# Two transformer layers with attention and routed expert feed-forward networks

A Trainium2 kernel in raw Bass, and a series of changes to it. Each change is traced through the code, then its result is given.

The kernel takes four sequences of 512 tokens through two layers, with one `Fori` loop per engine and semaphores alone ordering the engines. In layer 1 the vector engine turns the routing into weights `WT`; the sync engine writes them to `d_w` and spreads two rows per expert over 128 partitions with `spread(e)`. For each expert the Pool engine scales `XT` into `XS`, the tensor engine makes two products in the banks of `expert_banks(e)`, the scalar and vector engines turn them into `C3` and `HE`, and a third product in `B_O` is weighted and added to `YT`. The first `WINDOW` experts run ahead of attention pass 1, which finds row maxima in 44 score groups over three banks from `B_S` up; the next ones are interleaved with it by `PASS1_AT`. Pass 2 recomputes the scores with the maxima subtracted, and `pv1_group` multiplies the exponentials by `VP` in `B_PV`.

## The inputs

The reference program's inputs, by name, type and shape:

~~~text
L0_attn_hidden_states: float32 [4, 512, 128]
L0_attn_Wq: float32 [128, 128]
L0_attn_bq: float32 [128]
L0_attn_Wk: float32 [128, 128]
L0_attn_bk: float32 [128]
L0_attn_Wv: float32 [128, 128]
L0_attn_bv: float32 [128]
L0_attn_Wo: float32 [128, 128]
L0_attn_bo: float32 [128]
L0_attn_rel_emb: float32 [257, 8]
L0_attn_M: float32 [16, 8, 8]
L0_attn_z: float32 [16, 8]
L0_attn_gate_alpha: float32 []
L0_ffn_gate_w: float32 [128, 8]
L0_ffn_ew1: float32 [8, 128, 256]
L0_ffn_ew2: float32 [8, 128, 256]
L0_ffn_ew3: float32 [8, 256, 128]
L0_ffn_sw1: float32 [128, 256]
L0_ffn_sw2: float32 [128, 256]
L0_ffn_sw3: float32 [256, 128]
L1_attn_Wq_amp: float32 [128, 128]
L1_attn_Wk_amp: float32 [128, 128]
L1_attn_Wq_phi: float32 [128, 128]
L1_attn_Wk_phi: float32 [128, 128]
L1_attn_Wv: float32 [128, 128]
L1_attn_Wo: float32 [128, 128]
L1_attn_score_log_scale: float32 [16]
L1_ffn_gate_w: float32 [8, 128]
L1_ffn_w1: float32 [8, 128, 128]
L1_ffn_b1: float32 [8, 128]
L1_ffn_w2: float32 [8, 128, 128]
L1_ffn_b2: float32 [8, 128]
L1_ffn_w3: float32 [8, 128, 128]
L1_ffn_b3: float32 [8, 128]
L1_ffn_sw1: float32 [256, 128]
L1_ffn_sw2: float32 [256, 128]
L1_ffn_sw3: float32 [128, 256]
~~~

## The kernel

This version passes the check below. Parts that the changes do not touch are left out, as marked.

~~~python
from contextlib import ExitStack
from math import log, pi, sqrt
import numpy as np
import concourse.bass as bass
from concourse import mybir
F32 = mybir.dt.float32
BF16 = mybir.dt.bfloat16
ALU = mybir.AluOpType
ACT = mybir.ActivationFunctionType
AX = mybir.AxisListType
P = 128
B, S, D = 4, 512, 128
H, HD = 16, 8
T = S // P
E = 8
F0 = 256
HID = 128
REL = 128
NQ = 32
UQ = 64
NU = S // UQ
G2 = UQ // NQ
SLOTS = 6
ROWS = 2 * SLOTS * HD
Q_RUNS = ((0, 3), (3, 2), (5, 1))
K_RUNS = ((0, 3, 0), (3, 2, 1), (5, 1, 2))
RING = 14
TILE = H * UQ
NEG = -1e30
LN_EPS = 1e-5
X_GROUPS = (range(T - 1), range(T - 1, T))
B_H, B_U, B_O, B_PV, B_MISC, B_S = 0, 1, 2, 3, 4, 5
NSB = 3
AMP_BANK = (B_S + 2, B_MISC)
COLS_A = [("WqT", D), ("WkT", D), ("WvT", D), ("gate0", E), ("MZ", D + H), ("ident", P), ("idx", E),
          ("bq", 1), ("bk", 1), ("e_near", 1), ("e_far", 1), ("alpha", 1), ("sls", 1), ("halfpi", 1),
          ("b1", E), ("b2", E), ("b3", E), ("mean8", P), ("maskn", P), ("maskt", P), ("bo", D), ("bv", D),
          ("WoT", D), ("sw1", F0), ("sw2", F0), ("sw3", 2 * D)]
COLS_B = [("ew1", E * F0), ("ew2", E * F0), ("ew3", E * 2 * D)]
COLS_C = [("Wqa", D), ("Wka", D), ("Wqp", D), ("Wkp", D), ("Wv1", D), ("WoT1", D), ("gate1", E),
          ("tw1", E * HID), ("tw2", E * D), ("tw3", E * HID), ("tsw1", F0), ("tsw2", F0), ("tsw3", 2 * D)]
def ffn_banks(s):
    return (B_S + 2, B_MISC) if s < FFN_BEFORE and s % 2 else (B_H, B_U)
def expert_banks(e):
    return (B_S, B_S + 1) if e < WINDOW and e % 2 else (B_H, B_U)
def offsets(cols):
    at, out = 0, {}
    for name, n in cols:
        out[name] = (at, n)
        at += n
    return out, at
OFF_A, NA = offsets(COLS_A)
OFF_B, NB = offsets(COLS_B)
OFF_C, NC = offsets(COLS_C)
SLOTS0 = NU * T
AT_MAX, AT_SUB, AT_EXP, AT_PV, AT_EVAC = 4, 7, 8, 9, 12
AT_NATURAL, AT_BACK, AT_OUT = 17, 18, 19
NSLOT0 = (NU - 2) * T + AT_OUT + 1
FFN_BEFORE = 10
ORDER1 = (1, 0)
PASS1_AT = {3: (3, 7, 10, 12), 4: (15, 19, 22, 24), 5: (28, 32, 35, 37)}
MID = 6
PASS2_AT = {7: (1, 3, 5)}
WINDOW = 3
FFN_AT = {4: 10, 8: 11, 12: 12, 17: 13, 21: 14, 25: 15, 29: 16, 33: 17}
FFN_LAST = 33
AT_MIX = FFN_LAST + 5
def program(nc, x, wa, wb, wc, etab, out):
    ctx = ExitStack()
    with ctx:
        def sb(name, shape, dt=F32):
            return ctx.enter_context(nc.sbuf_tensor(name, shape, dt))
        def sem(name):
            s = ctx.enter_context(nc.semaphore(name))
            return s
        of_layer = ([], [])
        def sem0(name):
            s = sem(name)
            of_layer[0].append(s)
            return s
        def sem1(name):
            s = sem(name)
            of_layer[1].append(s)
            return s
        WA = sb("WA", [P, NA])
        WB = sb("WB", [P, NB])
        WC = sb("WC", [P, NC])
        def w(name, a=0, n=None):
            for off, t in ((OFF_A, WA), (OFF_B, WB), (OFF_C, WC)):
                if name in off:
                    at, width = off[name]
                    return t[:, at + a:at + a + (width if n is None else n)]
        ET = sb("ET", [P, 4 * P], BF16)
        QBD = sb("QBD", [P, H // 2, 2, S], BF16)
        KS = sb("KS", [P, 2, H // 2, S], BF16)
        QR = sb("QR", [P, H, S], BF16)
        KL = KS[:, :, :, :].rearrange("p a b s -> p (a b) s")
        QL = QR
        VP = sb("VP", [P, T, H, 32])
        RG = sb("RG", [P, RING * TILE])
        MB = sb("MB", [P, 2, TILE])
        X = sb("X", [P, T, D])
        XN = sb("XN", [P, T, D])
        XT = sb("XT", [P, S])
        G = sb("G", [P, T, D])
        TH = sb("TH", [P, S])
        AA = sb("AA", [P, S])
        HH = sb("HH", [P, 2, 2, S])
        ACC = sb("ACC", [P, T, D])
        SS = sb("SS", [P, T, D])
# ... lines 111 to 113 left out
        NM = sb("NM", [H * T, P])
        NR = sb("NR", [H * T, P])
        NMP = sb("NMP", [H * T, 3, P], BF16)
        CTX = sb("CTX", [P, 2, P])
        RDN = sb("RDN", [P, 4 * H])
        CN = sb("CN", [P, D])
        CT = sb("CT", [P, P])
        GBV = sb("GBV", [P, D])
        IDB = sb("IDB", [P, P], BF16)
        MKN = sb("MKN", [P, P], BF16)
        MKT = sb("MKT", [P, P], BF16)
# ... lines 125 to 133 left out
        WMK = sb("WMK", [P, T, 2 * E])
        WT = SS[0:2 * E, :, :].rearrange("p t d -> p (t d)")
        hb1 = sb("hb1", [P, E])
        def region(at, n, dt=F32):
            v = RG[:, at:at + n]
            return v if dt is F32 else v.bitcast(dt)
        F3 = region(0, 3 * S).rearrange("p (a s) -> p a s", a=3)
        R3 = region(3 * S, 3 * S).rearrange("p (a s) -> p a s", a=3)
        PARTS = region(6 * S, 9 * S // 2, BF16).rearrange("p (a c s) -> p a c s", a=3, c=3)
        QEO = region(11 * S, 3 * S, BF16).rearrange("p (a c s) -> p a c s", a=2, c=3)
        QMIN, QEX, SG, QMAX = (region((14 + i) * S, S) for i in range(4))
        NAB, EX, U1, C1, LNU, TP, ATP, SQ, RT = (region(2 * S * i, 2 * S).rearrange("p (t s) -> p t s", t=2) for i in range(9))
        SI, CO = (region((22 + 2 * i) * S, 2 * S).rearrange("p (t s) -> p t s", t=2) for i in range(2))
# ... lines 147 to 149 left out
        PCOL = (0, 512, 896, 1152)
        PH = 1280
        PL = region(0, 2 * 4 * PH).rearrange("p (b j n) -> p b j n", b=2, j=4)
        CT1 = region(20 * S, 2 * S).rearrange("p (a s) -> p a s", a=2)
        CN1 = region(22 * S, S).rearrange("p (t d) -> p t d", t=T)
        CTT = region(23 * S, S)
        XZ = region(24 * S, S).rearrange("p (t d) -> p t d", t=T)
        XS = region(26 * S, 2 * S).rearrange("p (a s) -> p a s", a=2)
        YT = G[:, :, :].rearrange("p t d -> p (t d)")
        C3 = (HH[:, 0, 0, :], ACC[:, :, :].rearrange("p t d -> p (t d)"))
        HE = HH[:, 0, 1, :]
        CC = HH[:, 1, :, :]
        def spread_of(e):
            if 2 <= e < 6:
                return region((6 + 2 * e) * S, 2 * S).rearrange("p (a s) -> p a s", a=2)
            return MB[:, e % 2, :].rearrange("p (a s) -> p a s", a=2)
        PS = ctx.enter_context(nc.psum_tensor("PS", [P, 8, 512], F32))
        def bank(i, n=512, a=0):
            return PS[:, i, a:a + n]
        d_q = nc.dram_tensor("d_q", [3, HD, H, S], BF16).ap()
        d_k = nc.dram_tensor("d_k", [2, SLOTS, HD, H, S], BF16).ap()
        d_e = nc.dram_tensor("d_e", [6, HD, H, S], BF16).ap()
        d_m = nc.dram_tensor("d_m", [2, H * G2, NQ], F32).ap()
        d_c = nc.dram_tensor("d_c", [2, 3, 2, HD, H, S], BF16).ap()
        d_n = nc.dram_tensor("d_n", [3, H * T, P], BF16).ap()
        d_w = nc.dram_tensor("d_w", [2 * E, S], F32).ap()
        d_t = nc.dram_tensor("d_t", [3, 2 * HD, 4 * P], BF16).ap()
        s_wa, s_wb, s_wc, s_et, s_etd, s_etl = (sem(n) for n in ("wa_in", "wb_in", "wc_in", "etab_in", "etab_out", "etab_set"))
        s_pre_pool, s_pre_dve, s_gexp, s_etp = (sem(n) for n in ("pool_set", "dve_set", "gate_exp", "etab_parts"))
        x_first, first_norm = sem("x_first_in"), sem("first_norm")
# ... lines 180 to 198 left out
        qmax_ready, kf_ready, hi_ready, rest_ready, mid_ready, kparts_ready, gn_ready = (
            sem0(n) for n in ("qmax", "k_far", "hi_parts", "rests", "mid_parts", "k_far_parts", "global_scaled"))
        ga_ready = sem0("silu_tanh0")
        var1, rstd1, xn1, xt_ps1, xt1 = (sem0(n) for n in ("var1", "rstd1", "xn1", "xt_psum1", "xt1"))
        amp_ps, phi_ps, v_ps1, lg_ps1, tp_sb, v_set1, lg_read1 = (
            sem1(n) for n in ("amp_psum", "phi_psum", "v_psum1", "logits_psum1", "phase", "v_set1", "logits_read1"))
        ex_r, u_r, ln_r, amp_r, sq_r, msq_ps, rt_r, abs_r, cos_r, parts1, dc_out, l1_in = (
            sem1(n) for n in ("exp_abs", "one_plus", "ln", "amp", "amp_sq", "meansq_psum", "rms", "phase_abs",
                              "cos_sin", "parts1", "parts1_in_dram", "stacked1"))
        lge_r, lgx_r, wm_r, wt_ps, wt_r, dw_out, wb_in0, wb_in1, wb_in2, wb_in3, xs_r = (
            sem1(n) for n in ("l1_route_diff", "l1_route_exp", "weights1", "weights_psum", "weights_t", "weights_in_dram",
                              "expert_spread0", "expert_spread1", "expert_spread2", "expert_spread3", "xs"))
        wb_in = (wb_in0, wb_in1, wb_in2, wb_in3)
        hu1_ps, th1_r, h1_r, fo1_ps, y_c, y_add, yt_ps, yn_r = (
            sem1(n) for n in ("hu1_psum", "tanh1", "hh1", "ffn1_psum", "expert_term", "y_added", "y_psum", "y_used"))
        s1_ps, s1_max, nmt_ps, nm_r, dn_out, nm_in = (
            sem1(n) for n in ("s1_psum", "s1_maxed", "max1_transposed", "neg_max", "neg_max_in_dram", "neg_max_in"))
        s2_ps, p1_r, pv1, ctx1, nat1_ps, cn1, back1_ps, ctt_r, at1_ps, ga1, xo_r = (
            sem1(n) for n in ("s2_psum", "probs1", "pv1", "ctx1", "ctx1_natural", "ctx1_normed", "ctx1_back_psum",
                              "ctx1_back", "attn1_psum", "gelu_tanh1", "x_out"))
        cs_r = sem1("cos_sin_scaled")
        x_next, var_next, rstd_next, xn_next, xt_next_ps, xt_next = (
            sem1(n) for n in ("x_next_in", "var_next", "rstd_next", "xn_next", "xt_next_psum", "xt_next"))
        abz_r, hi1_r, rest1_r, mid1_r = (sem1(n) for n in ("amp_abs", "hi_parts1", "rests1", "mid_parts1"))
        c1_r, lnsq_r, dc_q, he_r, c3_r, c3m_r, sig1_r, y1_r = (
            sem1(n) for n in ("softplus_rest", "ln_meansq", "q_parts1_in_dram", "hidden1", "gate1_rows", "gate1_masked", "sigmoid1", "silu1"))
        def from_layer0_to_1(eng, b):
            eng.sem_inc(s_l0_ended, 1)
            eng.wait_ge(s_l1_cleared, b + 1)
            eng.nop(nofuse=True)
        def end_sequence(eng, b):
            eng.sem_inc(s_ended, 1)
            eng.wait_ge(s_ended, (b + 1) * 5)
            eng.nop(nofuse=True)
        block = ctx.enter_context(nc.Block())
        @block.sync
        def _(sp):
# ... lines 236 to 250 left out
            with sp.Fori(0, B) as b:
# ... lines 252 to 290 left out
                sp.wait_ge(sub_pool, 3 * NU)
                sp.wait_ge(s_l0_ended, (b + 1) * 4)
                sp.nop(nofuse=True)
                for s in of_layer[0]:
                    sp.sem_clear(s)
                sp.wait_ge(wt_r, 1)
                sp.dma_start(d_w, WT[:, :]).then_inc(dw_out, 16)
                sp.wait_ge(dw_out, 16)
                def spread(e):
                    if e >= 4:
                        sp.wait_ge(xs_r, e - 3)
                    if e >= 6:
                        sp.wait_ge(c3m_r, e - 5)
                        sp.wait_ge(xs_r, e - 5)
                    for a in range(2):
                        sp.dma_start(spread_of(e)[:, a, :], d_w[a * E + e:a * E + e + 1, :].to_broadcast([P, S])
                                     ).then_inc(wb_in[e % 4], 16)
                spread(0)
                spread(1)
                for n, t in enumerate(ORDER1):
                    sp.wait_ge(parts1, n + 1)
                    sp.dma_start(d_c[t].rearrange("c u d h s -> (d h) (c u) s"),
                                 PARTS1[:, t, :, :, :].rearrange("p c u s -> p (c u) s")).then_inc((dc_q, dc_out)[t], 16)
                sp.wait_ge(dc_out, 16)
                for first, n, part in K_RUNS:
                    r = 2 * first * HD
# ... lines 317 to 326 left out
                for e in range(4, E):
                    spread(e)
                sp.wait_ge(nm_r, 1)
                sp.dma_start(d_n.rearrange("c r n -> r c n"), NMP[:, :, :]).then_inc(dn_out, 16)
                sp.wait_ge(dn_out, 16)
# ... lines 332 to 337 left out
        def _(pool):
            nc.gpsimd.memset(QBD[:, :, :, :], 0.0).then_inc(s_pre_pool, 1)
            nc.gpsimd.memset(VP[:, :, :, :], 0.0).then_inc(s_pre_pool, 1)
            nc.gpsimd.memset(half[:, :], -0.5).then_inc(s_pre_pool, 1)
            pool.wait_ge(s_pre_pool, 3)
            v2 = VP[:, :, :, :].rearrange("p t (a two) c -> p (t a) two c", two=2)
            for two in range(2):
                nc.gpsimd.memset(v2[:, :, two, 16 + 8 * two:24 + 8 * two], 1.0).then_inc(s_pre_pool, 1)
            pool.wait_ge(s_pre_pool, 5)
            pool.wait_ge(first_norm, 1)
            nc.gpsimd.tensor_tensor(rs[:, :], ve[:, :], half[:, :], ALU.pow).then_inc(first_norm, 1)
            with pool.Fori(0, B) as b:
                nc.gpsimd.memset(QEO.rearrange("p a c s -> p (a c s)").bitcast(F32), 0.0).then_inc(qeo_zero, 1)
                pool.wait_ge(qeo_zero, 1)
                nc.gpsimd.memset(QR[ROWS:P, :, :].rearrange("p h s -> p (h s)").bitcast(F32), 0.0).then_inc(qr_zero, 1)
                pool.wait_ge(qr_zero, 1)
                pool.wait_ge(qk_sb, 2)
                nc.gpsimd.tensor_scalar(QMIN, F3[:, 0, :], 0.0, None, ALU.min).then_inc(qmin_ready, 1)
                nc.gpsimd.tensor_scalar(F3[:, 2, 0:S // 2], F3[:, 1, 0:S // 2], w("e_near"), None, ALU.add).then_inc(kf_ready, 1)
                nc.gpsimd.tensor_scalar(F3[:, 2, S // 2:S], F3[:, 1, S // 2:S], w("e_far"), None, ALU.add).then_inc(kf_ready, 1)
                pool.wait_ge(hi_ready, 3)
                nc.gpsimd.tensor_tensor(R3[:, 2, :], F3[:, 2, :], PARTS[:, 2, 0, :], ALU.subtract).then_inc(rest_ready, 1)
                pool.wait_ge(mid_ready, 2)
                nc.gpsimd.tensor_tensor(PARTS[:, 2, 2, :], R3[:, 2, :], PARTS[:, 2, 1, :], ALU.subtract).then_inc(kparts_ready, 1)
                nc.gpsimd.tensor_scalar(QMAX, F3[:, 0, :], 0.0, None, ALU.max).then_inc(qmax_ready, 1)
                pool.wait_ge(qexp_ready, 1)
                pool.wait_ge(qmax_ready, 1)
                nc.gpsimd.tensor_tensor(SG, QMAX, QEX, ALU.add).then_inc(sg_ready, 1)
                pool.wait_ge(gn_ready, 1)
                nc.gpsimd.tensor_tensor(G[:, :, :], G[:, :, :], GBV[:, None, :].to_broadcast([P, T, D]), ALU.add).then_inc(g_ready, 1)
                for u in range(NU):
                    pool.wait_ge(mb_in[u % 2], 16 * (u // 2 + 1))
                    for kb in range(1, T):
                        tile = region((T * u + kb) % RING * TILE, TILE)
                        pool.wait_ge(red_done, T * u + kb + 1)
                        nc.gpsimd.tensor_tensor(tile, tile, MB[:, u % 2, :], ALU.subtract).then_inc(sub_pool, 1)
                for n, tiles in enumerate(X_GROUPS):
                    a, z = tiles[0], tiles[-1] + 1
                    pool.wait_ge(var1, n + 1)
                    if n:
                        pool.wait_ge(rstd1, n)
                    nc.gpsimd.tensor_tensor(rs[:, a:z], ve[:, a:z], half[:, a:z], ALU.pow).then_inc(rstd1, 1)
                pool.wait_ge(xt1, 2)
                from_layer0_to_1(pool, b)
                def weighted(e):
                    pool.wait_ge(wb_in[e % 4], 32 * (e // 4 + 1))
                    if e >= 2:
                        pool.wait_ge(hu1_ps, 2 + e - 1)
                    nc.gpsimd.tensor_tensor(XS[:, e % 2, :], XT[:, :], spread_of(e)[:, 0, :], ALU.mult).then_inc(xs_r, 1)
                def added(e):
                    pool.wait_ge(y_c, e + 1)
                    if e:
                        pool.wait_ge(y_add, e)
                    nc.gpsimd.tensor_tensor(YT[:, :], YT[:, :], CC[:, e % 2, :], ALU.add).then_inc(y_add, 1)
                def masked(e):
                    pool.wait_ge(c3_r, e + 1)
                    nc.gpsimd.tensor_tensor(C3[e % 2], C3[e % 2], spread_of(e)[:, 1, :], ALU.mult).then_inc(c3m_r, 1)
                weighted(0)
                weighted(1)
# ... lines 397 to 402 left out
                added(E - 1)
                pool.wait_ge(var_next, 1)
                nc.gpsimd.tensor_tensor(rs[:, :], ve[:, :], half[:, :], ALU.pow).then_inc(rstd_next, 1)
                end_sequence(pool, b)
        @block.tensor
        def _(pe):
# ... lines 409 to 412 left out
            def transpose_tiles(done, src=XN, to=B_MISC):
                for t in range(T):
                    last = nc.tensor.transpose(bank(to, P, t * P), src[:, t, :], w("ident"))
                last.then_inc(done, 1)
            def transpose_group(n):
                pe.wait_ge(xn1, n + 1)
                for t in X_GROUPS[n]:
                    last = nc.tensor.transpose(bank(B_S + 2, P, t * P), XN[:, t, :], w("ident"))
                last.then_inc(xt_ps1, 1)
            def ffn_hidden(s):
                e, fi = s // 2, s % 2
                if s > FFN_BEFORE:
                    pe.wait_ge(hh_ready, s)
                elif s >= 2:
                    pe.wait_ge(hh_ready, s - 1)
                mm(bank(ffn_banks(s)[0]), w("sw1", fi * P, P) if e == 0 else w("ew1", (e - 1) * F0 + fi * P, P), XT[:, :],
                   start=True, stop=True)
            def ffn_gate(s):
                e, fi = s // 2, s % 2
                mm(bank(ffn_banks(s)[1]), w("sw2", fi * P, P) if e == 0 else w("ew2", (e - 1) * F0 + fi * P, P), XT[:, :],
                   start=True, stop=True).then_inc(hu_ps, 1)
# ... lines 434 to 446 left out
            def out_after(s):
                return s // 2 - 1 if s >= 2 and s % 2 == 0 else None
            def ffn_one(s):
                ffn_hidden(s)
                ffn_gate(s)
                if out_after(s) is not None:
                    ffn_out(out_after(s))
            def ffn_piece(i, second):
                if i in FFN_AT:
                    (ffn_gate if second else ffn_hidden)(FFN_AT[i])
                if i - 1 in FFN_AT and out_after(FFN_AT[i - 1]) is not None:
                    ffn_out(out_after(FFN_AT[i - 1]), range(2, T) if second else range(2))
                if i == FFN_LAST + 2 and second:
                    ffn_out(E)
# ... lines 461 to 484 left out
            def max_transpose(v):
                pe.wait_ge(m1_ready, v + 1)
                if v >= 4 and v % 2 == 0:
                    pe.wait_ge(ss_ready, (v - 4) // 2 + 1)
                elif v:
                    pe.wait_ge(m2_ready, v)
                nc.tensor.transpose(PS[0:H * G2, B_MISC, 0:P], M1[:, 0:H * G2], w("ident")).then_inc(mt_ps, 1)
# ... lines 492 to 506 left out
            def natural(c):
                pe.wait_ge(ctx_ready, 2 * c + 2)
                if c < T - 1:
                    pe.wait_ge(m2_ready, 2 * c + 4)
                else:
                    pe.wait_ge(ss_ready, c)
                for a in range(2):
                    last = nc.tensor.transpose(bank(B_MISC, P, a * P), CTX[:, a, :], w("ident"))
                last.then_inc(nat_ps, 1)
            def back(c):
                pe.wait_ge(cn_ready, c + 1)
                nc.tensor.transpose(bank(B_MISC, P), CN[:, :], w("ident")).then_inc(back_ps, 1)
            def attn_out(c):
                pe.wait_ge(ct_ready, c + 1)
                mm(bank(B_MISC, P), CT[:, :], w("WoT"), start=True, stop=True).then_inc(at_ps, 1)
            def ffn1_shared(s):
                pe.wait_ge(s_wc, 16)
                if s:
                    pe.wait_ge(h1_r, s)
                mm(bank(B_H), w("tsw1", s * P, P), XT[:, :], start=True, stop=True)
                mm(bank(B_U), w("tsw2", s * P, P), XT[:, :], start=True, stop=True).then_inc(hu1_ps, 1)
            def ffn1_shared_out():
                pe.wait_ge(h1_r, 2)
                pe.wait_ge(v_set1, 1)
                mm(bank(B_O), w("tsw3", 0, D), HH[:, 0, 0, :], start=True, stop=False)
                mm(bank(B_O), w("tsw3", D, D), HH[:, 0, 1, :], start=False, stop=True).then_inc(fo1_ps, 1)
            def expert1_in(e):
                pe.wait_ge(xs_r, e + 1)
                if e == 0:
                    pe.wait_ge(h1_r, 2)
                elif e == 1:
                    pe.wait_ge(lnsq_r, 2)
                else:
                    pe.wait_ge(he_r, e - 1 if e <= WINDOW else e)
                    pe.wait_ge(c3_r, e - 1 if e <= WINDOW else e)
                mm(bank(expert_banks(e)[0]), w("tw1", e * HID, HID), XS[:, e % 2, :], start=True, stop=True)
                mm(bank(expert_banks(e)[1]), w("tw3", e * HID, HID), XS[:, e % 2, :], start=True, stop=True).then_inc(hu1_ps, 1)
            def expert1_out(e):
                pe.wait_ge(he_r, e + 1)
                pe.wait_ge(y_c, e) if e else pe.wait_ge(yn_r, 1)
                mm(bank(B_O), w("tw2", e * D, D), HE, start=True, stop=True).then_inc(fo1_ps, 1)
            def s1_bank(n, tile, heads):
                if n >= NSB:
# ... lines 550 to 569 left out
                        last = mm(o[:, 0:P], IDB[:, :], MKT[:, :], start=False, stop=True, skip_group_check=True)
                        at += width
                    last.then_inc(s2_ps, 1)
            def pv1_group(gq):
                half_, two = gq // 2, gq % 2
                pe.wait_ge(p1_r, 12 * (gq + 1))
                if gq == 2:
                    pe.wait_ge(ctx1, 1)
                if gq == 0:
                    pe.wait_ge(wt_r, 1)
                for kb in range(T):
                    for j in range(4):
                        h = half_ * 8 + 2 * j + two
                        last = mm(PS[32 * j:32 * j + 32, B_PV, kb * P:S], VP[:, kb, h, :],
                                  PL[:, gq % 2, j, PCOL[kb]:PCOL[kb] + S - kb * P],
                                  start=two == 0 and kb == 0, stop=two == 1 and kb == T - 1, skip_group_check=True)
                last.then_inc(pv1, 1)
            pe.wait_ge(first_norm, 3)
            transpose_tiles(first_norm, XZ, B_U)
            pe.wait_ge(first_norm, 5)
            with pe.Fori(0, B) as b:
                mm(bank(B_H), w("WqT"), XT[:, :], start=True, stop=True).then_inc(proj_q, 1)
                mm(bank(B_U), w("WkT"), XT[:, :], start=True, stop=True).then_inc(proj_k, 1)
                for t in range(T):
                    last = mm(bank(B_O, P, t * P), XT[:, t * P:(t + 1) * P], w("WvT"), start=True, stop=True)
# ... lines 595 to 650 left out
                for n, t in enumerate(ORDER1):
                    pe.wait_ge(tp_sb, n + 1)
                    pe.wait_ge(sq_r, n + 1)
                    mm(bank(B_S + n), w("mean8"), SQ[:, t, :], start=True, stop=True).then_inc(msq_ps, 1)
                pe.wait_ge(wm_r, 1)
                for t in range(T):
                    last = nc.tensor.transpose(PS[0:2 * E, B_PV, t * P:(t + 1) * P], WMK[:, t, :], w("ident"))
                last.then_inc(wt_ps, 1)
                ffn1_shared_out()
                expert1_in(0)
# ... lines 661 to 665 left out
                pe.wait_ge(amp_r, 2)
                pe.wait_ge(c3_r, WINDOW)
                pe.wait_ge(l1_in, 16 * 6)
                n = 0
# ... lines 670 to 720 left out
        def _(act):
            A = nc.scalar.activation
            act.wait_ge(s_wa, 16)
            A(gate_e, w("alpha"), ACT.Exp, scale=-1.0).then_inc(s_gexp, 1)
            def ffn_tanh(s):
                act.wait_ge(hu_ps, s + 1)
                if s:
                    act.wait_ge(hh_ready, s)
                A(TH[:, :], bank(ffn_banks(s)[0]), ACT.Tanh, scale=0.5).then_inc(th_ready, 1)
            def exp_tile(v, kb):
                if kb == 0:
                    act.wait_ge(sub_dve, v + 1)
                else:
                    act.wait_ge(sub_pool, 3 * v + kb)
                tile = region((4 * v + kb) % RING * TILE, TILE)
                A(tile, tile, ACT.Exp, scale=1.0 / sqrt(HD)).then_inc(p_ready, 1)
            with act.Fori(0, B) as b:
                act.wait_ge(proj_q, 1)
                A(F3[:, 0, :], bank(B_H), ACT.Identity, bias=w("bq")).then_inc(qk_sb, 1)
                act.wait_ge(proj_k, 1)
                A(F3[:, 1, :], bank(B_U), ACT.Identity, bias=w("bk")).then_inc(qk_sb, 1)
                act.wait_ge(qk_sb, 2)
                A(PARTS[:, 0:2, 0, :], F3[:, 0:2, :], ACT.Copy).then_inc(hi_ready, 1)
# ... lines 744 to 800 left out
                A(ATP, TP, ACT.Abs).then_inc(abs_r, 1)
                act.wait_ge(lge_r, 1)
                A(EQ[:, :, :], KEY[:, :, :], ACT.Exp).then_inc(lgx_r, 1)
                def tanh1(s):
                    act.wait_ge(hu1_ps, s + 1)
                    if s:
                        act.wait_ge(h1_r, s)
                    A(TH[:, :], bank(B_H), ACT.Tanh, scale=0.5).then_inc(th1_r, 1)
                def expert_act(e):
                    act.wait_ge(hu1_ps, 3 + e)
                    if e == 0:
                        act.wait_ge(h1_r, 2)
                    else:
                        act.wait_ge(sig1_r, e)
                    A(TH[:, :], bank(expert_banks(e)[0]), ACT.Tanh, scale=0.5, bias=hb1[:, e:e + 1]).then_inc(th1_r, 1)
                    if e >= 2:
                        act.wait_ge(y_c, e - 1)
                    elif e == 0:
                        act.wait_ge(fo1_ps, 1)
                    A(C3[e % 2], bank(expert_banks(e)[1]), ACT.Identity, bias=w("b3", e, 1)).then_inc(c3_r, 1)
                    act.wait_ge(th1_r, 3 + e)
                    if e:
                        act.wait_ge(he_r, e)
                    A(AA[:, :], TH[:, :], ACT.Identity, scale=0.5, bias=halfc).then_inc(sig1_r, 1)
                tanh1(0)
                act.wait_ge(abs_r, 1)
                A(SI, TP, ACT.Sin, scale=pi).then_inc(cos_r, 1)
                A(CO, ATP, ACT.Sin, scale=-pi, bias=w("halfpi")).then_inc(cos_r, 1)
                for n, t in enumerate(ORDER1):
                    act.wait_ge(u_r, n + 1)
# ... lines 831 to 834 left out
                for n, t in enumerate(ORDER1):
                    act.wait_ge(msq_ps, n + 1)
                    A(RT[:, t, :], bank(B_S + n), ACT.Ln, bias=epsc).then_inc(lnsq_r, 1)
                for n, t in enumerate(ORDER1):
                    act.wait_ge(lnsq_r, n + 1)
                    A(RT[:, t, :], RT[:, t, :], ACT.Exp, scale=-0.5, **({} if t else {"bias": qbias})).then_inc(rt_r, 1)
                tanh1(1)
                for n, t in enumerate(ORDER1):
                    act.wait_ge(cs_r, n + 1)
                    A(PARTS1[:, t, 0, :, :], CS4[:, t, :, :], ACT.Copy).then_inc(hi1_r, 1)
                for n, t in enumerate(ORDER1):
                    act.wait_ge(rest1_r, n + 1)
                    A(PARTS1[:, t, 1, :, :], R4[:, t, :, :], ACT.Copy).then_inc(mid1_r, 1)
                for e in range(MID + 1):
                    expert_act(e)
                def exp1(n):
                    for c, (at, width) in enumerate(((0, 512), (512, 384), (896, 384))):
                        act.wait_ge(s2_ps, 3 * n + c + 1)
                        if n >= 8 and c == 0:
                            act.wait_ge(pv1, n // 4 - 1)
                        A(PL[:, n // 4 % 2, n % 4, at:at + width], bank(B_S + c, width), ACT.Exp).then_inc(p1_r, 1)
                for gq in range(4):
                    for j in range(4):
# ... lines 858 to 871 left out
        def _(dve):
            V = nc.vector
            steps = [0]
            def link(ins):
                steps[0] += 1
                ins.then_inc(chain_dve, 1)
                dve.wait_ge(chain_dve, steps[0])
# ... lines 879 to 888 left out
            V.memset(ET[ROWS:P, :], 0.0)
            V.tensor_scalar(hb1[:, :], w("b1"), 0.5, None, ALU.mult)
            V.tensor_copy(IDB[:, :], w("ident"))
            V.tensor_copy(MKN[:, :], w("maskn"))
            link(V.tensor_copy(MKT[:, :], w("maskt")))
            dve.wait_ge(s_et, 16)
            ep = HH[0:2 * HD, 0, :, :].rearrange("p a s -> p (a s)").bitcast(BF16)[:, 0:3 * S].rearrange("p (c s) -> p c s", c=3)
            e_f, e_r = TH[0:2 * HD, :], AA[0:2 * HD, :]
            link(V.tensor_copy(ep[:, 0, :], e_f))
            link(V.tensor_tensor(e_r, e_f, ep[:, 0, :], ALU.subtract))
# ... lines 899 to 905 left out
            def norm_stats(done, src=X):
                for t in range(T):
                    last = V.bn_stats(st[:, t, :], src[:, t, :])
                link(last)
                for t in range(T):
                    last = V.bn_aggr(mv[:, t, :], st[:, t, :])
                link(last)
                V.tensor_scalar(ve[:, :], mv[:, :, 1], LN_EPS, None, ALU.add).then_inc(done, 1)
            def norm_apply(rstd, done, src=X, to=XN):
                dve.wait_ge(rstd, 1)
                for t in range(T):
                    last = V.tensor_scalar(to[:, t, :], src[:, t, :], mv[:, t, 0:1], rs[:, t:t + 1], ALU.subtract, ALU.mult)
                last.then_inc(done, 1)
            def set_v(ready, done):
                dve.wait_ge(ready, 1)
                v = bank(B_O).rearrange("p (a two d) -> p a two d", two=2, d=HD)
                o = VP[:, :, :, :].rearrange("p t (a two) c -> p (t a) two c", two=2)
                for two in range(2):
                    last = V.tensor_copy(o[:, :, two, 8 * two:8 * two + 8], v[:, :, two, :])
                last.then_inc(done, 1)
            def over(v):
                return v[:, :, None].to_broadcast([P, T, E])
            idx = w("idx")[:, None, :].to_broadcast([P, T, E])
            def first_max(a, m, oh):
                link(V.tensor_reduce(m, a, AX.X, ALU.max))
                link(V.tensor_tensor(KEY[:, :, :], a, over(m), ALU.is_equal))
                link(V.tensor_tensor(KEY[:, :, :], KEY[:, :, :], idx, ALU.mult))
                link(V.tensor_reduce(km[:, :], KEY[:, :, :], AX.X, ALU.max))
                link(V.tensor_tensor(oh, KEY[:, :, :], over(km), ALU.is_equal))
            def without(a, oh):
                link(V.scalar_tensor_tensor(out=a, in0=oh, scalar=-3e38, in1=a, op0=ALU.mult, op1=ALU.add))
            def split(full, rest, parts):
                link(V.tensor_copy(parts[0], full))
                link(V.tensor_tensor(rest, full, parts[0], ALU.subtract))
                link(V.tensor_copy(parts[1], rest))
                return V.tensor_tensor(parts[2], rest, parts[1], ALU.subtract)
            def ffn_hh(s):
                e, fi = s // 2, s % 2
                dve.wait_ge(th_ready, s + 1)
                link(V.scalar_tensor_tensor(out=AA[:, :], in0=TH[:, :], scalar=1.0, in1=bank(ffn_banks(s)[0]), op0=ALU.add, op1=ALU.mult))
                if e >= 2:
                    dve.wait_ge(fo_ps, e - 1)
                V.tensor_tensor(HH[:, e % 2, fi, :], AA[:, :], bank(ffn_banks(s)[1]), ALU.mult).then_inc(hh_ready, 1)
                dve.wait_ge(hh_ready, s + 1)
            def ffn_acc(e):
# ... lines 951 to 959 left out
            def ffn_dve(s):
                ffn_hh(s)
                if s >= 2 and s % 2 == 0:
                    ffn_acc(s // 2 - 1)
# ... lines 964 to 978 left out
            def norm_group(n):
                dve.wait_ge(rstd1, n + 1)
                for t in X_GROUPS[n]:
                    last = V.tensor_scalar(XN[:, t, :], X[:, t, :], mv[:, t, 0:1], rs[:, t:t + 1], ALU.subtract, ALU.mult)
                last.then_inc(xn1, 1)
            def xt_group(n):
                dve.wait_ge(xt_ps1, n + 1)
                a, z = X_GROUPS[n][0] * P, (X_GROUPS[n][-1] + 1) * P
                V.tensor_copy(XT[:, a:z], PS[:, B_S + 2, a:z]).then_inc(xt1, 1)
# ... lines 988 to 991 left out
            dve.wait_ge(first_norm, 4)
            V.tensor_copy(XT[:, :], bank(B_U)).then_inc(first_norm, 1)
            dve.wait_ge(first_norm, 5)
            dve.nop(nofuse=True)
            dve.sem_clear(chain_dve)
            with dve.Fori(0, B) as b:
# ... lines 998 to 1108 left out
                link(V.tensor_reduce(m1[:, :], LG[:, :, :], AX.X, ALU.max))
                V.tensor_tensor(KEY[:, :, :], LG[:, :, :], over(m1), ALU.subtract).then_inc(lge_r, 1)
                for n, t in enumerate(ORDER1):
                    dve.wait_ge(ex_r, n + 1)
# ... lines 1113 to 1117 left out
                def shared_hh(s):
                    dve.wait_ge(th1_r, s + 1)
                    link(V.scalar_tensor_tensor(out=AA[:, :], in0=TH[:, :], scalar=1.0, in1=bank(B_H), op0=ALU.add, op1=ALU.mult))
                    link(V.tensor_scalar(AA[:, :], AA[:, :], 0.5, None, ALU.mult))
                    V.tensor_tensor(HH[:, 0, s, :], AA[:, :], bank(B_U), ALU.mult).then_inc(h1_r, 1)
                    dve.wait_ge(h1_r, s + 1)
                shared_hh(0)
                set_v(v_ps1, v_set1)
                dve.wait_ge(lgx_r, 1)
                link(V.tensor_reduce(m2[:, :], EQ[:, :, :], AX.X, ALU.add))
                link(V.reciprocal(m2[:, :], m2[:, :]))
# ... lines 1129 to 1139 left out
                link(V.tensor_tensor(WMK[:, :, E:2 * E], OH1[:, :, :], OH2[:, :, :], ALU.add))
                V.tensor_tensor(WMK[:, :, 0:E], WM[:, :, :], WMK[:, :, E:2 * E], ALU.mult).then_inc(wm_r, 1)
                dve.wait_ge(cos_r, 2)
                dve.wait_ge(amp_r, 2)
# ... lines 1144 to 1147 left out
                for n, t in enumerate(ORDER1):
                    dve.wait_ge(rt_r, n + 1)
                    V.tensor_tensor(CS4[:, t, :, :], CS4[:, t, :, :], RT[:, t, None, :].to_broadcast([P, 2, S]), ALU.mult
                                    ).then_inc(cs_r, 1)
                dve.wait_ge(wt_ps, 1)
                V.tensor_copy(WT[:, :], PS[0:2 * E, B_PV, :]).then_inc(wt_r, 1)
                for n, t in enumerate(ORDER1):
                    dve.wait_ge(hi1_r, n + 1)
# ... lines 1156 to 1158 left out
                    dve.wait_ge(mid1_r, n + 1)
                    dve.wait_ge(rest1_r, n + 1)
                    V.tensor_tensor(PARTS1[:, t, 2, :, :], R4[:, t, :, :], PARTS1[:, t, 1, :, :], ALU.subtract).then_inc(parts1, 1)
                shared_hh(1)
                dve.wait_ge(fo1_ps, 1)
                V.tensor_copy(YT[:, :], bank(B_O)).then_inc(yn_r, 1)
                def expert_h(e):
                    dve.wait_ge(sig1_r, e + 1)
                    dve.wait_ge(fo1_ps, e + 1)
                    V.scalar_tensor_tensor(out=HE, in0=bank(expert_banks(e)[0]), scalar=w("b1", e, 1), in1=AA[:, :],
                                           op0=ALU.add, op1=ALU.mult).then_inc(he_r, 1)
                def expert_y(e):
                    dve.wait_ge(fo1_ps, e + 2)
                    dve.wait_ge(c3m_r, e + 1)
                    if e >= 2:
                        dve.wait_ge(y_add, e - 1)
                    V.scalar_tensor_tensor(out=CC[:, e % 2, :], in0=bank(B_O), scalar=w("b2", e, 1), in1=C3[e % 2],
                                           op0=ALU.add, op1=ALU.mult).then_inc(y_c, 1)
                expert_h(0)
                for e in range(1, WINDOW):
                    expert_h(e)
                    expert_y(e - 1)
                expert_y(WINDOW - 1)
                n = 0
                for tile in range(T):
                    per = (4, 2, 1, 1)[tile]
                    for h0 in range(0, H, per):
                        width = (tile + 1) * P
                        dve.wait_ge(s1_ps, n + 1)
                        V.tensor_reduce(M1[:, :].rearrange("p (h t) -> p h t", t=T)[:, h0:h0 + per, tile],
                                        bank(B_S + n % NSB, per * width).rearrange("p (a k) -> p a k", k=width),
                                        AX.X, ALU.max).then_inc(s1_max, 1)
                        n += 1
                        for e, (_, at_h, _, at_y) in PASS1_AT.items():
                            if n == at_h:
                                expert_h(e)
                            if n == at_y:
                                expert_y(e)
                dve.wait_ge(nmt_ps, 1)
                link(V.tensor_scalar(NM[:, :], PS[0:H * T, B_MISC, 0:P], -1.0, None, ALU.mult))
                split(NM[:, :], NR[:, :], [NMP[:, c, :] for c in range(3)]).then_inc(nm_r, 1)
                for e in range(MID, E):
                    expert_h(e)
                    expert_y(e)
                dve.wait_ge(x_next, 16)
                norm_stats(var_next, XN)
                norm_apply(rstd_next, xn_next, XN, XZ)
                dve.wait_ge(xs_r, E)
                dve.wait_ge(xt_next_ps, 1)
                V.tensor_copy(XT[:, :], bank(B_U)).then_inc(xt_next, 1)
                rd1 = RDN[:, 0:2 * H].rearrange("p (a two) -> p a two", two=2)
                for a in range(2):
                    dve.wait_ge(nat1_ps, a + 1)
                    n1 = bank((B_MISC, B_H)[a]).rearrange("p (a two d) -> p a two d", two=4, d=HD)
                    link(V.reciprocal(rd1, n1[:, :, 2:4, 0]))
                    link(V.tensor_tensor(CN1[:, 2 * a:2 * a + 2, :].rearrange("p t (a two d) -> p (t a) two d", two=2, d=HD),
                                         n1[:, :, 0:2, :], rd1[:, :, :, None].to_broadcast([P, H, 2, HD]), ALU.mult))
                    V.engine_nop().then_inc(cn1, 1)
                dve.wait_ge(back1_ps, 1)
                V.tensor_copy(CTT, bank(B_U)).then_inc(ctt_r, 1)
                dve.wait_ge(ga1, 1)
                V.scalar_tensor_tensor(out=AA[:, :], in0=TH[:, :], scalar=1.0, in1=bank(B_O), op0=ALU.add, op1=ALU.mult
                                       ).then_inc(y1_r, 1)
                dve.wait_ge(y1_r, 1)
                dve.wait_ge(at1_ps, 1)
                link(V.tensor_tensor(AA[:, :], AA[:, :], bank(B_PV), ALU.mult))
                xf = X[:, :, :].rearrange("p t d -> p (t d)")
                V.scalar_tensor_tensor(out=xf, in0=AA[:, :], scalar=0.5, in1=xf, op0=ALU.mult, op1=ALU.add).then_inc(xo_r, 1)
                dve.wait_ge(xo_r, 1)
                end_sequence(dve, b)
                dve.sem_clear(chain_dve)
def kernel(**inputs):
# ... lines 1231 to 1233 left out
    def col(v):
        return np.asarray(v).reshape(P, 1)
    by_dim = np.arange(D).reshape(H, HD).T.ravel()
    def a0(n):
        return g["L0_attn_" + n]
    def f0(n):
        return g["L0_ffn_" + n]
    def a1(n):
        return g["L1_attn_" + n]
    def f1(n):
        return g["L1_ffn_" + n]
# ... lines 1245 to 1253 left out
    def rows(v):
        return np.broadcast_to(v[None, :], (P, v.shape[0]))
    def two(v):
        return v.reshape(2, P, -1).transpose(1, 0, 2).reshape(P, -1)
    rel = a0("rel_emb")
    parts = {
# ... lines 1260 to 1263 left out
        "alpha": np.broadcast_to(a0("gate_alpha").reshape(1, 1), (P, 1)), "sls": col(np.tile(a1("score_log_scale"), HD)),
# ... lines 1265 to 1277 left out
    def pack(cols):
        return np.ascontiguousarray(np.concatenate([parts[n].reshape(P, k) for n, k in cols], 1, dtype=np.float32))
# ... lines 1280 to 1288 left out
    args = [nc.dram_tensor(n, a.shape, mybir.dt.from_np(a.dtype), kind="ExternalInput").ap() for n, a in arrays.items()]
    args.append(nc.dram_tensor("out", (B * S, D), F32, kind="ExternalOutput").ap())
# ... lines 1291 to 1294 left out
~~~

## The check

Each version is built for the chip and then run in the instruction-level simulator with its race detector on. The run must end, and the outputs must be finite and agree with the reference within bounds. A version can fail by a data race (a PSUM bank conflict among them), a semaphore race, a deadlock, NaN or inf, wrong values, a read of memory that it has not written, or a refusal by the build. The simulator fills memory that was never written with NaN and refuses most reads of bytes that still belong to an earlier tile.

## Change 1, to the kernel above

This one passes the check and is taken as given; some later changes start from it.

~~~diff
--- before.py
+++ after.py
@@ -297,8 +297,6 @@
                 sp.dma_start(d_w, WT[:, :]).then_inc(dw_out, 16)
                 sp.wait_ge(dw_out, 16)
                 def spread(e):
-                    if e >= 4:
-                        sp.wait_ge(xs_r, e - 3)
                     if e >= 6:
                         sp.wait_ge(c3m_r, e - 5)
                         sp.wait_ge(xs_r, e - 5)
~~~

## Change 2, to the kernel above

~~~diff
--- before.py
+++ after.py
@@ -1165,7 +1165,7 @@
                 def expert_h(e):
                     dve.wait_ge(sig1_r, e + 1)
                     dve.wait_ge(fo1_ps, e + 1)
-                    V.scalar_tensor_tensor(out=HE, in0=bank(expert_banks(e)[0]), scalar=w("b1", e, 1), in1=AA[:, :],
+                    V.scalar_tensor_tensor(out=HE, in0=bank(B_H), scalar=w("b1", e, 1), in1=AA[:, :],
                                            op0=ALU.add, op1=ALU.mult).then_inc(he_r, 1)
                 def expert_y(e):
                     dve.wait_ge(fo1_ps, e + 2)
@@ -1174,11 +1174,9 @@
                         dve.wait_ge(y_add, e - 1)
                     V.scalar_tensor_tensor(out=CC[:, e % 2, :], in0=bank(B_O), scalar=w("b2", e, 1), in1=C3[e % 2],
                                            op0=ALU.add, op1=ALU.mult).then_inc(y_c, 1)
-                expert_h(0)
-                for e in range(1, WINDOW):
+                for e in range(2):
                     expert_h(e)
-                    expert_y(e - 1)
-                expert_y(WINDOW - 1)
+                    expert_y(e)
                 n = 0
                 for tile in range(T):
                     per = (4, 2, 1, 1)[tile]
@@ -1197,7 +1195,7 @@
                 dve.wait_ge(nmt_ps, 1)
                 link(V.tensor_scalar(NM[:, :], PS[0:H * T, B_MISC, 0:P], -1.0, None, ALU.mult))
                 split(NM[:, :], NR[:, :], [NMP[:, c, :] for c in range(3)]).then_inc(nm_r, 1)
-                for e in range(MID, E):
+                for e in range(5, E):
                     expert_h(e)
                     expert_y(e)
                 dve.wait_ge(x_next, 16)
~~~

The change makes `expert_h` read `B_H` for every expert, pairs `expert_h` with `expert_y` for experts 0 and 1 ahead of pass 1, and starts the later loop at 5. Two things are to be checked: whether `expert_h(e)` reads the bank that `expert1_in(e)` fills, and whether the vector engine runs each expert exactly once, in an order matching the other engines' counts of `he_r` and `y_c`.

`expert_banks(1)` is `(B_S, B_S + 1)`, since 1 is odd and below `WINDOW`, so `expert1_in(1)` puts its first product in bank 5, while `expert_h(1)` now reads `B_H`, bank 0. The next writer of bank 0 is `expert1_in(2)`, which waits for `he_r` and `c3_r` at `e - 1`, that is 1: only expert 0's readers. `expert_h(1)` waits for `sig1_r` at 2, which rests on `hu1_ps` at 4 from `expert1_in(1)`, and for `fo1_ps` at 2, raised by `expert1_out(0)`. Neither count includes `expert1_in(2)`, whose own increment takes `hu1_ps` to 5. The tensor engine's write of `B_H` and the vector engine's read of `B_H` are unordered, a bank collision on the chip as well. The value would also be another expert's product.

The vector engine now runs experts 0 and 1, then 3, 4 and 5 from `PASS1_AT`, then 5 again with 6 and 7: expert 2 is missing. `expert_h(3)` waits for `fo1_ps` at 4 from `expert1_out(2)`, which waits for `he_r` at 3, and that third increment could come only from `expert_h(3)` itself. This circle lies behind expert 1's read, so the collision is met first.

Verdict: it fails with a data race.

Result: the version failed with a data race.

~~~text
PsumBankConflict: PSUM bank conflict (core 0): DVE READ(PS) and the earlier PE WRITE(PS) both use PSUM bank 0, partitions 0-31, and nothing orders them: the earlier instruction is PE instruction #1848 and engine DVE is only synchronized with PE instructions through #1847. Two engines may not access one 2048-byte PSUM bank within the same 32-partition quadrant at the same time, reads included and whether or not their bytes overlap (here partitions 0-127 on PE and 0-127 on DVE): the bank is one single-ported RAM per partition and the hardware does not arbitrate. On trn2 the NEFF runs to completion and NRT reports TRAINIUM_NC_ERROR_TYPE_PSUM_COLLISION (NRT_EXEC_COMPLETED_WITH_ERR, code 1004), a colliding read can return corrupted data and a colliding Activation or DVE write is mostly dropped; measured for every pairing of a PE write, an Activation read or write and a DVE read or write in one block, clean across quadrants and across banks. Order the two with a semaphore wait, or put them on different banks. (neuron-cc's scheduler fences such pairs, in a pass concourse does not run; Tile serializes the accesses to each PSUM bank.)
[cut]
~~~

## Change 3, on top of change 1

~~~diff
--- before.py
+++ after.py
@@ -58,10 +58,10 @@
 NSLOT0 = (NU - 2) * T + AT_OUT + 1
 FFN_BEFORE = 10
 ORDER1 = (1, 0)
-PASS1_AT = {3: (3, 7, 10, 12), 4: (15, 19, 22, 24), 5: (28, 32, 35, 37)}
+PASS1_AT = {4: (3, 7, 10, 12), 5: (20, 24, 27, 29)}
 MID = 6
 PASS2_AT = {7: (1, 3, 5)}
-WINDOW = 3
+WINDOW = 4
 FFN_AT = {4: 10, 8: 11, 12: 12, 17: 13, 21: 14, 25: 15, 29: 16, 33: 17}
 FFN_LAST = 33
 AT_MIX = FFN_LAST + 5
@@ -302,7 +302,7 @@
                         sp.wait_ge(xs_r, e - 5)
                     for a in range(2):
                         sp.dma_start(spread_of(e)[:, a, :], d_w[a * E + e:a * E + e + 1, :].to_broadcast([P, S])
-                                     ).then_inc(wb_in[e % 4], 16)
+                                     ).then_inc(wb_in[e % 2], 16)
                 spread(0)
                 spread(1)
                 for n, t in enumerate(ORDER1):
@@ -378,7 +378,7 @@
                 pool.wait_ge(xt1, 2)
                 from_layer0_to_1(pool, b)
                 def weighted(e):
-                    pool.wait_ge(wb_in[e % 4], 32 * (e // 4 + 1))
+                    pool.wait_ge(wb_in[e % 2], 32 * (e // 2 + 1))
                     if e >= 2:
                         pool.wait_ge(hu1_ps, 2 + e - 1)
                     nc.gpsimd.tensor_tensor(XS[:, e % 2, :], XT[:, :], spread_of(e)[:, 0, :], ALU.mult).then_inc(xs_r, 1)
~~~

The change raises `WINDOW` to 4, reschedules experts 4 and 5 in `PASS1_AT`, and counts spreads on `wb_in[e % 2]`, keeping four semaphores declared. Two things are to be checked: whether `weighted(e)` reaches its `wb_in` count only once both rows of `spread(e)` have landed, and whether expert 3's use of `B_S` and `B_S + 1` is ordered against those banks' other users.

On `wb_in[0]` the even experts now count together: `spread(0)` to 32, `spread(2)` to 64, `spread(4)` to 96. `weighted(2)` waits for `32 * (e // 2 + 1)`, which is 64. In the version it starts from, `spread` tests only `e >= 6`, so `spread(4)` sends its two copies without waiting for `weighted(2)`. Each copy spans 128 partitions and runs on 16 DMA engines, every engine adding 1 when its own share has landed.

The Trainium skill, "DMA: Bandwidth & Descriptors", warns that with two copies in flight on one semaphore the later one's early engines fill the earlier one's count. Here 32 from `spread(0)`, 30 from `spread(2)` and 2 from `spread(4)` already make 64. `weighted(2)` may then read `spread_of(2)[:, 0, :]` with partitions missing. `weighted(3)` stands the same way to `spread(5)` on `wb_in[1]`.

Expert 3 takes banks 5 and 6. `expert1_in(3)` waits for `he_r` and `c3_r` at 2, expert 1's reads, and `pe.wait_ge(c3_r, WINDOW)` asks for 4 ahead of pass 1. The semaphore count alone breaks the change.

Verdict: it fails with a semaphore race.

Result: the version failed with a semaphore race.

~~~text
SemaphoreRace: Pool (I-464) waits for semaphore $204 expert_spread0 >= 64, which can be met by SP (I-311) (incremented it to 48), SP (I-312) (incremented it to 64) and also by SP (I-326) (incremented it to 80), SP (I-327) (incremented it to 96): on hardware the wait may pass after either.
~~~

## Change 4, to the kernel above

~~~diff
--- before.py
+++ after.py
@@ -576,7 +576,7 @@
                 if gq == 2:
                     pe.wait_ge(ctx1, 1)
                 if gq == 0:
-                    pe.wait_ge(wt_r, 1)
+                    pe.wait_ge(nm_r, 1)
                 for kb in range(T):
                     for j in range(4):
                         h = half_ * 8 + 2 * j + two
~~~

The change makes the first `pv1_group` wait for `nm_r` where it waited for `wt_r`. Two things are to be checked: whether `nm_r` reaching 1 guarantees that the copy of `B_PV` into `WT` has finished before the matmuls write `B_PV`, and whether `nm_r` can reach 1 without any work that the tensor engine issues after this wait.

The copy of `B_PV` into `WT` raises `wt_r` on the vector engine. `sp` waits for it, writes `d_w`, waits for `dw_out`, and only then issues `spread(0)`. `weighted(0)` waits for 32 on `wb_in[0]`, `expert1_in(0)` for `xs_r` at 1, `expert_act(0)` for `hu1_ps` at 3, and `expert_h(0)` for `sig1_r` at 1. `expert_h(0)` stands ahead of pass 1 in the vector stream, and `nm_r` is raised after that pass. Semaphores therefore lead from the finished copy to `nm_r` at 1, and the matmuls into `B_PV` come after the read.

What `nm_r` needs from the tensor engine is pass 1: the score groups counted by `s1_ps`, the experts of `PASS1_AT`, and the transpose behind `nmt_ps`. Ahead of the new wait `pv1_group` waits for `p1_r` at 12, the exponentials of pass 2. The maxima that pass 2 subtracts are the parts in `NMP`, which `sp` forwards to `d_n` after `sp.wait_ge(nm_r, 1)`. By the time `p1_r` is 12, `nm_r` has already been raised, so the new wait needs nothing issued behind it.

Verdict: it passes the check.

Result: the version passed the check.

## Change 5, on top of change 1

~~~diff
--- before.py
+++ after.py
@@ -58,10 +58,10 @@
 NSLOT0 = (NU - 2) * T + AT_OUT + 1
 FFN_BEFORE = 10
 ORDER1 = (1, 0)
-PASS1_AT = {3: (3, 7, 10, 12), 4: (15, 19, 22, 24), 5: (28, 32, 35, 37)}
+PASS1_AT = {4: (3, 7, 10, 12), 5: (20, 24, 27, 29)}
 MID = 6
 PASS2_AT = {7: (1, 3, 5)}
-WINDOW = 3
+WINDOW = 4
 FFN_AT = {4: 10, 8: 11, 12: 12, 17: 13, 21: 14, 25: 15, 29: 16, 33: 17}
 FFN_LAST = 33
 AT_MIX = FFN_LAST + 5
@@ -205,10 +205,10 @@
         ex_r, u_r, ln_r, amp_r, sq_r, msq_ps, rt_r, abs_r, cos_r, parts1, dc_out, l1_in = (
             sem1(n) for n in ("exp_abs", "one_plus", "ln", "amp", "amp_sq", "meansq_psum", "rms", "phase_abs",
                               "cos_sin", "parts1", "parts1_in_dram", "stacked1"))
-        lge_r, lgx_r, wm_r, wt_ps, wt_r, dw_out, wb_in0, wb_in1, wb_in2, wb_in3, xs_r = (
+        lge_r, lgx_r, wm_r, wt_ps, wt_r, dw_out, wb_in0, wb_in1, xs_r = (
             sem1(n) for n in ("l1_route_diff", "l1_route_exp", "weights1", "weights_psum", "weights_t", "weights_in_dram",
-                              "expert_spread0", "expert_spread1", "expert_spread2", "expert_spread3", "xs"))
-        wb_in = (wb_in0, wb_in1, wb_in2, wb_in3)
+                              "expert_spread_even", "expert_spread_odd", "xs"))
+        wb_in = (wb_in0, wb_in1)
         hu1_ps, th1_r, h1_r, fo1_ps, y_c, y_add, yt_ps, yn_r = (
             sem1(n) for n in ("hu1_psum", "tanh1", "hh1", "ffn1_psum", "expert_term", "y_added", "y_psum", "y_used"))
         s1_ps, s1_max, nmt_ps, nm_r, dn_out, nm_in = (
@@ -302,7 +302,7 @@
                         sp.wait_ge(xs_r, e - 5)
                     for a in range(2):
                         sp.dma_start(spread_of(e)[:, a, :], d_w[a * E + e:a * E + e + 1, :].to_broadcast([P, S])
-                                     ).then_inc(wb_in[e % 4], 16)
+                                     ).then_inc(wb_in[e % 2], 16)
                 spread(0)
                 spread(1)
                 for n, t in enumerate(ORDER1):
@@ -378,7 +378,7 @@
                 pool.wait_ge(xt1, 2)
                 from_layer0_to_1(pool, b)
                 def weighted(e):
-                    pool.wait_ge(wb_in[e % 4], 32 * (e // 4 + 1))
+                    pool.wait_ge(wb_in[e % 2], 32 * (e // 2 + 1))
                     if e >= 2:
                         pool.wait_ge(hu1_ps, 2 + e - 1)
                     nc.gpsimd.tensor_tensor(XS[:, e % 2, :], XT[:, :], spread_of(e)[:, 0, :], ALU.mult).then_inc(xs_r, 1)
~~~

The change raises `WINDOW` to 4, reschedules experts 4 and 5 in `PASS1_AT`, and replaces the four spread semaphores with two, indexed by `e % 2`. Two things are to be checked: whether expert 3's reads of `B_S` and `B_S + 1` finish before pass 1 writes those banks, and whether each `wb_in` count in `weighted(e)` is reachable only after `spread(e)` has wholly landed.

`expert_banks(3)` is now `(B_S, B_S + 1)`. `expert_act(3)` reads both, its second read raising `c3_r` to 4, and `pe.wait_ge(c3_r, WINDOW)` asks for 4 ahead of pass 1. `expert_h(3)` raises `he_r` to 4, which `expert1_out(3)` awaits; with 3 gone from `PASS1_AT` that product belongs to the work ahead of the pass. The banks are read in time.

The two semaphores count by parity. `spread(0)`, `spread(2)` and `spread(4)` take `wb_in[0]` to 32, 64 and 96, and `weighted(2)` waits for 64. The only test left in `spread` is `e >= 6`, so `spread(4)` goes out while `weighted(2)` may still be waiting. Each spread is two copies of 128 partitions, and each of the 16 DMA engines adds 1 per copy as its own share lands, independently of the others.

An engine that is ahead can finish its parts of both copies of `spread(4)` while another still owes its parts of both copies of `spread(2)`: 32 + 30 + 2 is 64. `weighted(2)` then multiplies by a row that is not all there. `weighted(3)` and `spread(5)` repeat this on `wb_in[1]`.

Verdict: it fails with a semaphore race.

Result: the version failed with a semaphore race.

~~~text
SemaphoreRace: Pool (I-462) waits for semaphore $204 expert_spread_even >= 64, which can be met by SP (I-309) (incremented it to 48), SP (I-310) (incremented it to 64) and also by SP (I-324) (incremented it to 80), SP (I-325) (incremented it to 96): on hardware the wait may pass after either.
~~~

## Change 6, to the kernel above

~~~diff
--- before.py
+++ after.py
@@ -817,7 +817,7 @@
                         act.wait_ge(y_c, e - 1)
                     elif e == 0:
                         act.wait_ge(fo1_ps, 1)
-                    A(C3[e % 2], bank(expert_banks(e)[1]), ACT.Identity, bias=w("b3", e, 1)).then_inc(c3_r, 1)
+                    A(C3[e % 2], bank(B_U), ACT.Identity, bias=w("b3", e, 1)).then_inc(c3_r, 1)
                     act.wait_ge(th1_r, 3 + e)
                     if e:
                         act.wait_ge(he_r, e)
@@ -845,7 +845,7 @@
                 for n, t in enumerate(ORDER1):
                     act.wait_ge(rest1_r, n + 1)
                     A(PARTS1[:, t, 1, :, :], R4[:, t, :, :], ACT.Copy).then_inc(mid1_r, 1)
-                for e in range(MID + 1):
+                for e in range(6):
                     expert_act(e)
                 def exp1(n):
                     for c, (at, width) in enumerate(((0, 512), (512, 384), (896, 384))):
~~~

The change makes `expert_act` read `B_U` for `C3` in every expert and shortens the loop ahead of `exp1` from seven experts to six. Two things are to be checked: whether `B_U` holds the product that `expert1_in(e)` wrote for every expert, and whether `expert_act(6)` is still issued where the waits on `c3_r` and `sig1_r` need it.

`expert1_in(e)` writes its second product to `expert_banks(e)[1]`, which for expert 1 is `B_S + 1`, bank 6, and for experts 0 and 2 is `B_U`, bank 1. `expert_act(1)` now takes `C3[1]` from bank 1, behind `hu1_ps` at 4, and raises `c3_r` to 2. `expert1_in(2)` refills bank 1 once `he_r` and `c3_r` stand at `e - 1`, that is 1, which are expert 0's increments. It does not wait for `c3_r` at 2. Expert 1's read of `B_U` and the tensor engine's next write of `B_U` are thus unordered. By the Trainium skill, "PSUM — Partial Sum Buffer", a colliding read can return wrong data. The bank never held expert 1's product either.

Each `expert_act` adds 1 to `sig1_r`, and six calls ahead of `exp1` give 6. `expert_h(6)` waits for 7, and `PASS2_AT` lists only expert 7, whose `expert_act` itself waits for `sig1_r` at 7. That second fault would stall the engines after pass 1, long behind expert 1, so the bank conflict is met first.

Verdict: it fails with a data race.

Result: the version failed with a data race.

~~~text
PsumBankConflict: PSUM bank conflict (core 0): PE WRITE(PS) and the earlier Activation READ(PS) both use PSUM bank 1, partitions 0-31, and nothing orders them: the earlier instruction is Activation instruction #163 and engine PE is only synchronized with Activation instructions through #161. Two engines may not access one 2048-byte PSUM bank within the same 32-partition quadrant at the same time, reads included and whether or not their bytes overlap (here partitions 0-127 on Activation and 0-127 on PE): the bank is one single-ported RAM per partition and the hardware does not arbitrate. On trn2 the NEFF runs to completion and NRT reports TRAINIUM_NC_ERROR_TYPE_PSUM_COLLISION (NRT_EXEC_COMPLETED_WITH_ERR, code 1004), a colliding read can return corrupted data and a colliding Activation or DVE write is mostly dropped; measured for every pairing of a PE write, an Activation read or write and a DVE read or write in one block, clean across quadrants and across banks. Order the two with a semaphore wait, or put them on different banks. (neuron-cc's scheduler fences such pairs, in a pass concourse does not run; Tile serializes the accesses to each PSUM bank.)
[cut]
~~~
